# A change to a kernel

A Trainium2 kernel in raw Bass. Each change is traced through the code before it is run; then its result is given, and at the end why.

## The inputs

From the reference program:

~~~python
kernel_name = 'mk_prb_d1_jaxref_r4_fc8c6e'
_drawn_inputs = setup_inputs
def setup_inputs(seed: int=0):
    np.random.seed(seed)
    _w = jnp.asarray
    def _L0_attn_setup():
        import jax, jax.numpy as jnp
        import numpy as np
        H = 16
        D_IN = 512
        D_H = D_IN // H
        key = jax.random.key(seed)
        k1, k2, k3 = jax.random.split(key, 3)
        b, L = (2, 512)
        x = jax.random.normal(k1, (b, L, D_IN), dtype=jnp.float32)
        W_qkv = jax.random.normal(k2, (3 * D_IN, D_IN), dtype=jnp.float32) * D_IN ** (-0.5)
        W_o = jax.random.normal(k3, (D_IN, D_IN), dtype=jnp.float32) * D_IN ** (-0.5)
        return {'x': x, 'W_qkv': W_qkv, 'W_o': W_o}
    _L0_attn_in = _L0_attn_setup()
    def _L0_ffn_setup():
        import jax, jax.numpy as jnp
        import numpy as np
        EPS = 1e-06
        Q_B = 128.0
        def layer_norm(x):
            mean = jnp.mean(x, axis=-1, keepdims=True)
            var = jnp.var(x, axis=-1, keepdims=True)
            return (x - mean) / jnp.sqrt(var + EPS)
        def absmax_quant(x):
            gamma = jnp.max(jnp.abs(x), axis=-1, keepdims=True)
            x_hat = jnp.clip(x * Q_B / gamma, -Q_B + EPS, Q_B - EPS)
            return x_hat * gamma / Q_B
        def ternarize_weights(w):
            gamma = jnp.mean(jnp.abs(w))
            return jnp.sign(jnp.round(w / (gamma + EPS))) * gamma
        def bitlinear(x, w):
            xn = layer_norm(x)
            x_hat = xn + jax.lax.stop_gradient(absmax_quant(xn) - xn)
            w_hat = w + jax.lax.stop_gradient(ternarize_weights(w) - w)
            return jnp.einsum('bsd,od->bso', x_hat, w_hat)
        key = jax.random.key(seed)
        k1, k2, k3 = jax.random.split(key, 3)
        B, S, D = (4, 512, 512)
        x = jax.random.normal(k1, (B, S, D), dtype=jnp.float32)
        w_fc = jax.random.normal(k2, (4 * D, D), dtype=jnp.float32) / np.sqrt(D)
        w_proj = jax.random.normal(k3, (D, 4 * D), dtype=jnp.float32) / np.sqrt(4 * D)
        return {'x': x, 'w_fc': w_fc, 'w_proj': w_proj}
    _L0_ffn_in = _L0_ffn_setup()
    _d = {'L0_attn_x': _L0_attn_in['x'], 'L0_attn_W_qkv': _L0_attn_in['W_qkv'], 'L0_attn_W_o': _L0_attn_in['W_o'], 'L0_ffn_w_fc': _L0_ffn_in['w_fc'], 'L0_ffn_w_proj': _L0_ffn_in['w_proj']}
    _x0 = _d['L0_attn_x']
    _d['L0_attn_x'] = jax.random.normal(jax.random.fold_in(jax.random.key(seed), 1), (8, 1024, 512), dtype=_x0.dtype)
    del _x0
    return _d
def setup_inputs(seed=0):
    import zlib
    import numpy as np
    out = dict(_drawn_inputs(seed))
    spreads = {}
    factors = {}
    for name, (base, spread) in spreads.items():
        noise = np.random.default_rng([zlib.crc32(name.encode()), seed]).standard_normal(out[name].shape)
        drawn = base * np.exp(spread * noise) if base else spread * noise
        out[name] = jnp.asarray(drawn.astype(out[name].dtype))
    for name, factor in factors.items():
        out[name] = (out[name] * factor).astype(out[name].dtype)
    return out
~~~

## The kernel

This version passes the check below. Parts that the changes do not touch are left out, as marked.

~~~python
from contextlib import ExitStack
import concourse.bass as bass
from concourse import mybir
F32 = mybir.dt.float32
F32R = mybir.dt.float32r
F16 = mybir.dt.float16
ALU = mybir.AluOpType
ACT = mybir.ActivationFunctionType
AX = mybir.AxisListType
P = 128
B, L, D = 8, 1024, 512
H, DH = 16, 32
F = 4 * D
E3 = 3 * D
CD = D // P
CF = F // P
EPS_LN = 1e-5
EPS_BIT = 1e-6
TOP = 1024.0
QKV_TOP = 8.0
BANK = 512
TT = 512
STEPS = B * L // TT
UNITS1 = CF // 2
THIRDS = E3 // BANK
K_ROWS = 48
V_ROW = 32
AUG_UNIT = 2.0 ** 15
HG = 4
GROUPS = B * H // HG
KT_N = L // P
UNITS = 2 * KT_N
STACK = 3 * DH
AUG = STACK + 2
HEAD = L * DH
POOLED = (6, 5)
ADDS = sum(POOLED) - 2
def lin(g, k, c=0):
    if isinstance(g, int):
        return k * g + c
    r, a, o = g
    return r * (a * k) + (o * k + c)
def shift(g, d):
    return g + d if isinstance(g, int) else (g[0], g[1], g[2] + d)
def wait(eng, sem, value):
    if not isinstance(value, int) or value > 0:
        eng.wait_ge(sem, value)
def weight_stage(nc, W_qkv, W_o, w_fc, w_proj, keep):
    n_w = F * D
    with ExitStack() as ctx:
        sb = lambda name, shape, dt=F32: ctx.enter_context(nc.sbuf_tensor(name, shape, dt))
        sem = lambda name: ctx.enter_context(nc.semaphore(name))
# ... lines 53 to 65 left out
        ps = ctx.enter_context(nc.psum_tensor("weight_psum", [P, 4, BANK], F32))
        ps16 = ctx.enter_context(nc.psum_tensor("weight_psum16", [P, 3, 2 * BANK], F16))
        psw = ctx.enter_context(nc.psum_tensor("colsum_psum", [P, BANK], F32))
# ... lines 69 to 77 left out
        S = keep["scal"]
# ... lines 79 to 81 left out
        def _(sp):
            sp.dma_start(wqkv[:], W_qkv.rearrange("(j p) d -> p j d", p=P)).then_inc(ld["qkv"], 16)
            sp.dma_start(wfc[:], w_fc.rearrange("(j p) d -> p j d", p=P)).then_inc(ld["fc"], 16)
            sp.dma_start(wproj[:], w_proj.rearrange("(j p) f -> p j f", p=P)).then_inc(ld["proj"], 16)
            sp.dma_start(wo[:], W_o.rearrange("(j p) d -> p j d", p=P)).then_inc(ld["o"], 16)
# ... lines 87 to 108 left out
        def _(dve):
            count = [0]
            def link(ins):
                count[0] += 1
                ins.then_inc(step, 1)
                dve.wait_ge(step, count[0])
# ... lines 115 to 118 left out
            link(nc.vector.tensor_scalar(S["unscale"], total[:, 0:1], 1e-30, 1.0 / TOP, ALU.max, ALU.mult))
            nc.vector.reciprocal(S["scale"], S["unscale"]).then_inc(scaled, 1)
            dve.wait_ge(scaled, 1)
            link(nc.vector.tensor_scalar(S["vscale"], S["unscale"], TOP / QKV_TOP, None, ALU.mult))
            link(nc.vector.tensor_tensor(S["escale"], S["vscale"], S["vscale"], ALU.mult))
            link(nc.vector.tensor_scalar(S["escale"], S["escale"], DH ** -0.5, None, ALU.mult))
            def low_parts():
                for u, (c, j) in enumerate(u32):
                    dve.wait_ge(hi_out, u + 1)
                    cols = slice(j * BANK, (j + 1) * BANK)
                    nc.vector.scalar_tensor_tensor(keep["wl"][:, c, cols], ps[:, u % 4, :], S["scale"],
                                                   keep["wh"][:, c, cols], ALU.mult, ALU.subtract).then_inc(free32, 1)
            def ternary(k, name, rows, out, thr0, gamma):
                dve.wait_ge(ld[name], 16)
                flat = rows[:].rearrange("p a b -> p (a b)")
                if k == 1:
                    nc.vector.tensor_reduce(part[:, k:k + 1], rows[:], axis=AX.XY, op=ALU.add,
                                            apply_absolute_value=True).then_inc(parts, 1)
                dve.wait_ge(reduced, k + 1)
                link(nc.vector.tensor_scalar(gamma, total[:, k:k + 1], 1.0 / n_w, None, ALU.mult))
                link(nc.vector.tensor_scalar(thr[:, thr0:thr0 + 1], gamma, EPS_BIT, 0.5, ALU.add, ALU.mult))
                link(nc.vector.tensor_scalar(thr[:, thr0 + 1:thr0 + 2], thr[:, thr0:thr0 + 1], -1.0, None, ALU.mult))
                tern_rows = out[:].rearrange("p a b -> p (a b)")
                link(nc.vector.tensor_scalar(tern_rows, flat, thr[:, thr0 + 1:thr0 + 2], None, ALU.is_lt))
                nc.vector.scalar_tensor_tensor(tern_rows, flat, thr[:, thr0:thr0 + 1], tern_rows,
                                               ALU.is_gt, ALU.subtract).then_inc(tern, 1)
# ... lines 145 to 148 left out
            link(nc.vector.reciprocal(S["inv1"], S["gamma1"]))
            link(nc.vector.tensor_scalar(S["ninv1"], S["inv1"], -1.0, None, ALU.mult))
            nc.vector.tensor_tensor(S["gamma12"], S["gamma1"], S["gamma2"], ALU.mult)
            dve.wait_ge(ld["o"], 16)
# ... lines 153 to 173 left out
            def unit16(u, tiles):
                wait(pe, out16, u - 2)
                for r, tile in enumerate(tiles):
                    last = nc.tensor.transpose(ps16[:, u % 3, r * P:(r + 1) * P], tile, id16[:])
                last.then_inc(full16, 1)
# ... lines 179 to 196 left out
        def _(act):
            act.wait_ge(scaled, 1)
            for u, (c, j) in enumerate(u32):
                act.wait_ge(full32, u + 1)
                nc.scalar.activation(keep["wh"][:, c, j * BANK:(j + 1) * BANK], ps[:, u % 4, :], ACT.Copy,
                                     scale=S["scale"]).then_inc(hi_out, 1)
            act.wait_ge(ld["proj"], 16)
            nc.scalar.activation(t2[:], wproj[:], ACT.Abs, accum_out=part[:, 2:3]).then_inc(proj_part, 1)
# ... lines 205 to 212 left out
            for c in range(CD):
                act.wait_ge(wo_full, c + 1)
                nc.scalar.activation(keep["woh"][:, c, :], ps[:, c, :], ACT.Copy, scale=wo_scale[:, 0:1]).then_inc(wo_hi, 1)
def token_stage(nc, x, stack_dram, v_dram, yx_dram, keep):
    x_v = x.rearrange("(t p i) d -> t p i d", p=P, i=4)
# ... lines 218 to 220 left out
    with ExitStack() as ctx:
        sb = lambda name, shape, dt=F32: ctx.enter_context(nc.sbuf_tensor(name, shape, dt))
        sem = lambda name: ctx.enter_context(nc.semaphore(name))
# ... lines 224 to 241 left out
        psA = ctx.enter_context(nc.psum_tensor("psA", [P, 4, BANK], F32))
        psB = ctx.enter_context(nc.psum_tensor("psB", [P, 2, BANK], F32))
        psC = ctx.enter_context(nc.psum_tensor("psC", [P, 2, BANK], F32))
# ... lines 245 to 249 left out
        x2_ready, t_full, xh_ready, xl_ready = sem("x2_ready"), sem("t_full"), sem("xh_ready"), sem("xl_ready")
        a_full, g_ready, sq_ready = sem("a_full"), sem("g_ready"), sem("sq_ready")
        hh_ready, hl_ready = sem("hh_ready"), sem("hl_ready")
        g_added, sq_added = sem("g_added"), sem("sq_added")
# ... lines 254 to 257 left out
        S = keep["scal"]
        block = ctx.enter_context(nc.Block())
        last_adds = UNITS1 - 1
        PS = 9
        VS = 6
        qkv_of = [(0,), (1, 2), (3,), (4, 5), (6,), (7, 8), (9,), (10, 11)]
        def steps(eng, body):
            body(0, 0, True)
            body(1, 1, True)
            with eng.Fori(1, STEPS // 2 - 1) as n:
                body((n, 2, 0), 0, True)
                body((n, 2, 1), 1, True)
            body(STEPS - 2, 0, True)
            body(STEPS - 1, 1, False)
        def turn(t, k):
            return k * (t // 2) if isinstance(t, int) else t[0] * k + (t[2] // 2) * k
        def at(t):
            return t if isinstance(t, int) else t[0] * t[1] + t[2]
        def batch(t):
            return t // 2 if isinstance(t, int) else t[0] + t[2] // 2
        @block.sync
        def _(sp):
            sp.dma_start(xs[:, 0], x_v[0]).then_inc(x_loaded[0], 16)
            def body(t, s, has_next):
                if has_next:
                    nxt = shift(t, 1)
                    wait(sp, y_stored[1 - s], turn(nxt, 16))
                    sp.dma_start(xs[:, 1 - s], x_v[at(nxt)]).then_inc(x_loaded[1 - s], 16)
                for i in range(4):
                    sp.wait_ge(b_out, lin(t, 12, 3 * i + 3))
                    rows = P if s == 0 else K_ROWS
                    sp.dma_start(stack_v[batch(t)][s * P:s * P + rows, i, :],
                                 stack[0:rows, i % 2].rearrange("p j k d -> p (j k d)")).then_inc(stack_stored[i % 2], 16)
                    if s == 1:
                        sp.dma_start(v_v[batch(t)][V_ROW:P, i, :], vrow[V_ROW:P, i % 2, :]).then_inc(v_stored[i % 2], 16)
                sp.wait_ge(y_ready, lin(t, 4, 4))
                sp.dma_start(yx_v[at(t)], xs[:, s]).then_inc(y_stored[s], 16)
# ... lines 295 to 300 left out
        def _(pool):
            def norm(t, s):
                k = [0]
                def link(ins):
                    k[0] += 1
                    ins.then_inc(pool_step, 1)
                    pool.wait_ge(pool_step, lin(t, PS, k[0]))
# ... lines 308 to 319 left out
            def body(t, s, has_next):
                for j in range(1, UNITS1):
                    pool.wait_ge(g_ready, lin(t, UNITS1, j + 1))
                    if j == 1:
                        wait(pool, st_full, lin(t, 1))
                    else:
                        pool.wait_ge(g_added, lin(t, last_adds, j - 1))
                    nc.gpsimd.tensor_tensor(gacc[:], g[:, 0, :] if j == 1 else gacc[:], g[:, j % 4, :],
                                            ALU.add).then_inc(g_added, 1)
                pool.wait_ge(g_added, lin(t, last_adds, last_adds))
                nc.gpsimd.tensor_tensor(gacc[:, 0:BANK], gacc[:, 0:BANK], gacc[:, BANK:2 * BANK], ALU.add).then_inc(g_folded, 1)
                if has_next:
                    norm(shift(t, 1), 1 - s)
                pool.wait_ge(var_ready, lin(t, 1, 1))
                nc.gpsimd.tensor_tensor(st[:, 5, :], st[:, 4, :], keep["powers"][:, 0:4], ALU.pow).then_inc(rs_ready, 1)
# ... lines 335 to 337 left out
        def _(dve):
# ... lines 339 to 348 left out
            def normed(t, s):
                dve.wait_ge(pool_step, lin(t, PS, PS))
                dve.wait_ge(mv_ready, lin(t, 1, 1))
                wait(dve, t_full, lin(t, 4))
                for i in range(4):
                    last = nc.vector.tensor_scalar(x2[:, i, :], xs[:, s, i, :], mv[:, i, 0:1], sm[:, 6, i:i + 1],
                                                   ALU.subtract, ALU.mult)
                last.then_inc(x2_ready, 1)
            def low_qkv(t, s, u):
                i, third = divmod(u, THIRDS)
                heads = slice(third * (BANK // DH), (third + 1) * (BANK // DH))
                dve.wait_ge(b_hi, lin(t, 12, u + 1))
                dve.wait_ge(pool_step, lin(t, PS, PS))
                nc.vector.scalar_tensor_tensor(stack[:, i % 2, heads, 2, :],
                                               psB[:, u % 2, :].rearrange("p (j d) -> p j d", d=DH), rc[:, s, i:i + 1],
                                               stack[:, i % 2, heads, 0, :], ALU.mult, ALU.subtract).then_inc(b_out, 1)
            def low(t, s, chunks):
                for c in chunks:
                    dve.wait_ge(xh_ready, lin(t, 4, c + 1))
                    nc.vector.tensor_tensor(xl[:, s, c, :], psB[:, c % 2, :], xh[:, s, c, :],
                                            ALU.subtract).then_inc(xl_ready, 1)
            def add_square(t, j):
                dve.wait_ge(sq_ready, lin(t, UNITS1, j + 1))
                if j == 1:
                    wait(dve, st_full, lin(t, 1))
                else:
                    dve.wait_ge(sq_added, lin(t, last_adds, j - 1))
                nc.vector.tensor_tensor(sqacc[:], sq[:, 0, :] if j == 1 else sqacc[:], sq[:, j % 2, :],
                                        ALU.add).then_inc(sq_added, 1)
            def fold_squares(t):
                dve.wait_ge(sq_added, lin(t, last_adds, last_adds))
                nc.vector.tensor_tensor(sqacc[:, 0:BANK], sqacc[:, 0:BANK], sqacc[:, BANK:2 * BANK],
                                        ALU.add).then_inc(sq_folded, 1)
            def body(t, s, has_next):
                wait(dve, y_full, lin(t, 4))
                for j in range(UNITS1):
                    dve.wait_ge(g_ready, lin(t, UNITS1, j + 1))
                    pair = slice(2 * j, 2 * j + 2)
                    gj = g[:, j % 4, :].rearrange("p (a b) -> p a b", a=2)
                    nc.vector.tensor_scalar(hh[:, pair, :], gj, S["inv1"], None, ALU.mult).then_inc(hh_ready, 1)
                    if j >= 2:
                        add_square(t, j - 1)
                    dve.wait_ge(hh_ready, lin(t, UNITS1, j + 1))
                    nc.vector.scalar_tensor_tensor(hl[:, pair, :], gj, S["inv1"], hh[:, pair, :],
                                                   ALU.mult, ALU.subtract).then_inc(hl_ready, 1)
                    for u in qkv_of[j][:1]:
                        low_qkv(t, s, u)
                    if j == 5 and has_next:
                        stats(shift(t, 1), 1 - s)
                    if j == UNITS1 - 1:
                        add_square(t, j)
                        fold_squares(t)
                    for u in qkv_of[j][1:]:
                        low_qkv(t, s, u)
                k = [0]
                def link(ins):
                    k[0] += 1
                    ins.then_inc(st_step, 1)
                    dve.wait_ge(st_step, lin(t, VS, k[0]))
                dve.wait_ge(st_full, lin(t, 1, 1))
                nc.vector.tensor_scalar(st[:, 0:2, :], psB[:, 0, 0:8].rearrange("p (a b) -> p a b", a=2),
                                        1.0 / F, None, ALU.mult).then_inc(st_out, 1)
                dve.wait_ge(st_out, lin(t, 1, 1))
                mean, ms, var, var_eps, rs, rv, ratio = (st[:, j, :] for j in (0, 1, 2, 4, 5, 3, 6))
                link(nc.vector.tensor_tensor(var, mean, mean, ALU.mult))
                link(nc.vector.tensor_tensor(var, ms, var, ALU.subtract))
                link(nc.vector.tensor_scalar(var, var, 0.0, None, ALU.max))
                nc.vector.tensor_scalar(var_eps, var, EPS_BIT, None, ALU.add).then_inc(var_ready, 1)
                link(nc.vector.reciprocal(rv, var))
                nc.vector.tensor_scalar(mean, mean, S["ninv1"], None, ALU.mult)
                link(nc.vector.tensor_tensor(ratio, var, rv, ALU.mult))
                dve.wait_ge(rs_ready, lin(t, 1, 1))
                link(nc.vector.scalar_tensor_tensor(st[:, 7, :], rs, S["gamma12"], ratio, ALU.mult, ALU.mult))
                for i in range(4):
                    dve.wait_ge(y_full, lin(t, 4, i + 1))
                    if i:
                        dve.wait_ge(y_ready, lin(t, 4, i))
                    else:
                        wait(dve, y_ready, lin(t, 4))
                    nc.vector.scalar_tensor_tensor(cen, keep["colsum"][:], st[:, 0, i:i + 1],
                                                   psC[:, i % 2, :], ALU.mult, ALU.add).then_inc(cen_ready, 1)
                    dve.wait_ge(cen_ready, lin(t, 4, i + 1))
                    nc.vector.scalar_tensor_tensor(xs[:, s, i, :], cen, st[:, 7, i:i + 1], xs[:, s, i, :],
                                                   ALU.mult, ALU.add).then_inc(y_ready, 1)
                    if i == 0 and has_next:
                        normed(shift(t, 1), 1 - s)
                    if i in (1, 2) and has_next:
                        low(shift(t, 1), 1 - s, (2 * i - 2, 2 * i - 1))
            stats(0, 0)
            normed(0, 0)
# ... lines 439 to 441 left out
        def _(act):
            def high(t, s, chunks):
                for c in chunks:
                    act.wait_ge(t_full, lin(t, 4, c + 1))
                    nc.scalar.copy(xh[:, s, c, :], psB[:, c % 2, :]).then_inc(xh_ready, 1)
            def square(t, j):
                act.wait_ge(g_ready, lin(t, UNITS1, j + 1))
                if j >= 2:
                    act.wait_ge(sq_added, lin(t, last_adds, max(j - 2, 1)))
                else:
                    wait(act, sq_added, lin(t, last_adds))
                nc.scalar.activation(sq[:, j % 2, :], g[:, j % 4, :], ACT.Square).then_inc(sq_ready, 1)
            def evacuate(t, s, u):
# ... lines 455 to 462 left out
                act.wait_ge(pool_step, lin(t, PS, PS))
                rows = psB[:, u % 2, :].rearrange("p (j d) -> p j d", d=DH)
                nc.scalar.activation(stack[:, i % 2, heads, 0:2, :],
                                     rows.unsqueeze(2).to_broadcast([P, BANK // DH, 2, DH]), ACT.Copy,
                                     scale=rc[:, s, i:i + 1])
                if s == 0:
                    nc.scalar.activation(stack[:, i % 2, heads, 3, :], rows, ACT.Copy,
                                         scale=rc[:, s, i:i + 1]).then_inc(b_hi, 1)
                else:
                    nc.scalar.activation(vrow[:, i % 2, cols], psB[:, u % 2, :], ACT.Copy,
                                         scale=rc[:, s, i:i + 1]).then_inc(b_hi, 1)
            def body(t, s, has_next):
                for j in range(UNITS1):
                    act.wait_ge(a_full, lin(t, UNITS1, j + 1))
                    if j >= 4:
                        act.wait_ge(hl_ready, lin(t, UNITS1, j - 3))
                        act.wait_ge(g_added, lin(t, last_adds, max(j - 4, 1)))
                    else:
                        wait(act, hl_ready, lin(t, UNITS1, j - 3))
                        wait(act, g_added, lin(t, last_adds, j - 3))
                    nc.scalar.activation(g[:, j % 4, :], psA[:, 2 * (j % 2):2 * (j % 2) + 2, :], ACT.Gelu,
                                         scale=S["gamma1"]).then_inc(g_ready, 1)
                    if j:
                        square(t, j - 1)
                    for u in qkv_of[j][:1]:
                        evacuate(t, s, u)
                    if j == UNITS1 - 1:
                        square(t, j)
                    for u in qkv_of[j][1:]:
                        evacuate(t, s, u)
                if has_next:
                    high(shift(t, 1), 1 - s, range(CD))
            high(0, 0, range(CD))
            steps(act, body)
        @block.tensor
        def _(pe):
            def transposes(t, s, chunks, first=False):
                pe.wait_ge(x2_ready, lin(t, 1, 1))
                for c in chunks:
                    if c >= 2:
                        pe.wait_ge(xl_ready, lin(t, 4, c - 1))
                    elif c == 0 and not first:
                        pe.wait_ge(st_out, lin(t, 1))
                    elif c == 1 and not first:
                        pe.wait_ge(b_out, lin(t, 12))
                    for i in range(4):
# ... lines 509 to 511 left out
            def project_qkv(t, s, u):
                i, third = divmod(u, THIRDS)
                wait(pe, b_out, lin(t, 12, u - 1))
                cols = slice(third * BANK, (third + 1) * BANK)
                terms = [(xx, ww, c) for c in range(CD) for xx, ww in ((xh, "wh"), (xh, "wl"), (xl, "wh"))]
                for k, (xx, ww, c) in enumerate(terms):
                    last = nc.tensor.matmul(psB[:, u % 2, :], xx[:, s, c, i * P:(i + 1) * P], keep[ww][:, c, cols],
                                            start=(k == 0), stop=(k == len(terms) - 1))
                last.then_inc(b_full, 1)
# ... lines 521 to 527 left out
                                                acc[:, i * P:(i + 1) * P], keep["ones32"][:, 0:1], start=True, stop=True)
                last.then_inc(st_full, 1)
            def body(t, s, has_next):
                pe.wait_ge(xl_ready, lin(t, 4, 4))
                for j in range(UNITS1):
                    wait(pe, g_ready, lin(t, UNITS1, j - 1))
                    for b in range(2):
                        f = 2 * j + b
                        for c in range(CD):
                            w = keep["t1T"][:, c, f * P:(f + 1) * P]
                            for k, xx in enumerate((xh, xl)):
                                last = nc.tensor.matmul(psA[:, 2 * (j % 2) + b, :], w, xx[:, s, c, :],
                                                        start=(c == 0 and k == 0), stop=(c == CD - 1 and k == 1))
                    last.then_inc(a_full, 1)
                    for u in qkv_of[j]:
                        project_qkv(t, s, u)
                for i in range(4):
                    wait(pe, cen_ready, lin(t, 4, i - 1))
                    for f in range(CF):
                        if i == 0 and f % 2 == 0:
                            pe.wait_ge(hl_ready, lin(t, UNITS1, f // 2 + 1))
                        for k, h in enumerate((hh, hl)):
                            last = nc.tensor.matmul(psC[:, i % 2, :], h[:, f, i * P:(i + 1) * P],
                                                    keep["t2T"][:, f, :], start=(f == 0 and k == 0),
                                                    stop=(f == CF - 1 and k == 1))
                    last.then_inc(y_full, 1)
                    if i == 0:
                        hidden_sums(t)
                    elif i < 3 and has_next:
                        transposes(shift(t, 1), 1 - s, (2 * i - 2, 2 * i - 1))
            transposes(0, 0, range(CD), first=True)
            steps(pe, body)
DEN_STEPS = tuple(KT_N - n + 1 for n in POOLED)
X_LATE = 13
PER_GROUP = 2 * KT_N * HG
COLLECT = {5: (1, 1), 13: (0, 0)}
INVERT = {7: (1, 1), 15: (0, 0)}
SPREAD = {7: (1, 1), 15: (0, 0)}
NORMALISE = {2: (1, 0), 9: (1, 1)}
STORE = {3: (1, 0), 10: (1, 1)}
DEN = {1: (1, 1, 0), 2: (1, 1, 1), 3: (1, 1, 2), 4: (1, 1, 3), 10: (0, 0, 0), 11: (0, 0, 1), 12: (0, 0, 2)}
DEN_OUT = {5: (1, 1), 13: (0, 0)}
QK_LOAD = {0: 0, 3: 1, 6: 2, 9: 3}
ONES_LOAD = 12
ROWS_AT = 14
TILES = B * L // TT
HIGH_AT = 0
LOW_AT = 1
PROJECT_AT = 2
AHEAD = 4
def attention_output_stage(nc, stack_dram, v_dram, ot_dram, den_dram, yx_dram, out, keep):
    per_head = 2 * KT_N
    wide = 4 * DH
    flat = stack_dram.rearrange("b t e -> b (t e)")
    v_flat = v_dram.rearrange("b t e -> b (t e)")
    v_first = (2 * H * L) * DH - (L - TT) * E3
    ot_v = ot_dram.rearrange("(b g) f p q -> b f p g q", g=HG)
    yx_v = yx_dram.rearrange("(t i p) d -> t p i d", p=P, i=4)
    out_v = out.rearrange("b l d -> (b l) d").rearrange("(t i p) d -> t p i d", p=P, i=4)
    with ExitStack() as ctx:
        sb = lambda name, shape, dt=F32: ctx.enter_context(nc.sbuf_tensor(name, shape, dt))
        sem = lambda name: ctx.enter_context(nc.semaphore(name))
        qT = sb("q_stackT", [P, 4, HG, L], F16)
        kT = sb("k_stackT", [P, 4, HG, L], F16)
        v = sb("v_rows", [P, 2, HG, KT_N, DH])
        pr = sb("probs", [P, 8, HG, BANK])
        acc = sb("probs_sum", [P, 2, HG, BANK])
        oraw = sb("out_raw", [P, 2, BANK])
        den = sb("denominators", [P, BANK])
        few = sb("denominators_once", [P, 2, HG * BANK // P])
        rfew = sb("inverses_once", [P, 2, HG * BANK // P])
        rden = sb("inverse_denominators", [P, 2, BANK])
        on = sb("out_normed", [P, 2, BANK])
        mx = sb("half_maxima", [P, 2, HG, KT_N, 2])
        nm = sb("negated_maxima", [P, HG * KT_N])
        rows = sb("maxima_rows", [HG * KT_N, 2, P], F16)
        ones = sb("unit_rows", [2, HG * L], F16)
        psXS = ctx.enter_context(nc.psum_tensor("scores_for_maxima_and_scores", [P, 6, BANK], F32))
        psX, psS = psXS[:, 0:3], psXS[:, 3:6]
        psO = ctx.enter_context(nc.psum_tensor("outputs", [P, BANK], F32))
        psM = ctx.enter_context(nc.psum_tensor("misc", [P, BANK], F32))
# ... lines 609 to 611 left out
        x_full, max_done, nm_ready = sem("max_scores_full"), sem("max_done"), sem("negated_maxima_ready")
        a_full, high_rows, rows_ready = sem("maxima_transposed"), sem("maxima_rows_hi"), sem("maxima_rows_ready")
        aug_loaded = sem("maxima_loaded")
        s_full, exp_done, pv_done = sem("scores_full"), sem("exp_done"), sem("pv_done")
        added = sem("probs_added")
# ... lines 617 to 631 left out
        def bank(g, k):
            return (PER_GROUP * g + k) % 3
        def bank_free(g, k):
            return PER_GROUP * g + k - 2
        def slot(g, n):
            return g % n if isinstance(g, int) else g[2] % n
        def turn(g, k):
            return k * (g // 2) if isinstance(g, int) else g[0] * (2 * k) + (g[2] // 2) * k
        def at(g):
            return g if isinstance(g, int) else g[0] * g[1] + g[2]
        def batch(g):
            return g // 4 if isinstance(g, int) else g[0] + g[2] // 4
        def groups(eng, body):
            body(-2, range(X_LATE, UNITS))
            body(-1, range(UNITS))
            for g in range(GROUPS):
                body(g, range(UNITS))
        def adds(g, hf, j):
            return lin(g, ADDS, hf * (POOLED[0] - 1) + j)
        def product_bank(n):
            return n % 3 if n < 4 else n % 6
        def product_bank_free(n):
            return next((k + 1 for k in range(n - 1, -1, -1) if product_bank(k) == product_bank(n)), 0)
        def halves(t, i=3):
            return 4 * t + i + 1 if t < 2 else t + 7
        def exists(g):
            return not isinstance(g, int) or 0 <= g < GROUPS
        def due(table, g, w):
            if w not in table:
                return None
            back, *rest = table[w]
            owner = shift(g, -back)
            return (owner, *rest) if exists(owner) and exists(g) else None
        def maxima(g, w):
            ahead, first = (1, w + UNITS - X_LATE) if w < X_LATE else (2, w - X_LATE)
            n = shift(g, ahead)
            return [(n, 4 * first + k) for k in range(4)] if exists(n) else [None] * 4
        @block.sync
        def _(sp):
            def load_qk(n, h):
                rows_of = flat[batch(n)]
                wait(sp, s_full, lin(n, PER_GROUP, -3 * PER_GROUP))
                for dst, section, begin in ((kT, H * L * wide, 0), (qT, 0, DH)):
                    first = section + (slot(n, 4) * HG + h) * L * wide + begin
                    sp.dma_start_transpose(dst[:, slot(n, 4), h, :],
                                           rows_of[first:first + L * wide].rearrange("(r c) -> r c", c=wide)
                                           ).then_inc(qk_loaded[slot(n, 2)][h], 16)
            def load_ones(n):
                for h in range(HG):
                    sp.wait_ge(qk_loaded[slot(n, 2)][h], turn(n, 32) + 32)
                sp.dma_start(kT[STACK:AUG, slot(n, 4)].rearrange("a h l -> a (h l)"), ones[:]).then_inc(ones_loaded[slot(n, 2)], 16)
            def load_v(n):
                v_rows_of = v_flat[batch(n)]
                wait(sp, pv_done, lin(n, UNITS, 1 - UNITS))
                first = v_first + slot(n, 4) * HG * HEAD
                sp.dma_start(v[:, slot(n, 2)].rearrange("p h i d -> p h (i d)"),
                             v_rows_of[first:first + HG * HEAD].rearrange("(h p x) -> p h x", h=HG, p=P)
                             ).then_inc(v_loaded[slot(n, 2)], 16)
            def load_maxima(n):
                sp.wait_ge(rows_ready, lin(n, 1, 1))
                for a in range(2):
                    sp.dma_start(qT[STACK + a:STACK + a + 1, slot(n, 4)].rearrange("a h (t c) -> a (h t) c", c=P),
                                 rows[:, a, :]).then_inc(aug_loaded, 16)
            def collect(g, hf):
                sp.wait_ge(d_out, lin(g, 2, hf + 1))
                sp.dma_start(den_dram[0][hf], den[0:P:P // HG, :]).then_inc(den_stored, 16)
                sp.wait_ge(den_stored, lin(g, 32, 16 * hf + 16))
                sp.dma_start(few[:, hf, :], den_dram[0][hf].rearrange("h (a x) -> (h a) x", a=P // HG)).then_inc(few_loaded, 16)
            def spread(g, hf):
                sp.wait_ge(inverted, lin(g, 2, hf + 1))
                sp.dma_start(den_dram[1][hf].rearrange("h (a x) -> (h a) x", a=P // HG), rfew[:, hf, :]).then_inc(inv_stored, 16)
                sp.wait_ge(inv_stored, lin(g, 32, 16 * hf + 16))
                for h in range(HG):
                    sp.dma_start(rden[32 * h:32 * h + 32, hf, :],
                                 den_dram[1][hf][h:h + 1, :].to_broadcast([32, BANK])).then_inc(inv_loaded, 16)
            def load_out_tile(t):
                if t >= 2:
                    sp.wait_ge(ot_lo, halves(t - 2))
                if t >= TILES - 2:
                    sp.wait_ge(ot_stored[t % 2], 16 * GROUPS)
                sp.dma_start(ot[t % 2], ot_v[t // 2][t % 2]).then_inc(ot_loaded[t % 2], 16)
            def load_sum(t):
                if t == 2:
                    sp.wait_ge(pv_done, UNITS * GROUPS)
                    sp.wait_ge(added, ADDS * GROUPS)
                if t == 2 + min(POOLED):
                    sp.wait_ge(d_full, 2 * GROUPS)
                if t >= 10:
                    sp.wait_ge(out_stored[t % AHEAD], 16 * ((t - 8) // AHEAD + 1))
                sp.dma_start(y[t], yx_v[t]).then_inc(y_loaded[t % AHEAD], 16)
            def store_sum(t):
                sp.wait_ge(summed, 4 * t + 4)
                sp.dma_start(out_v[t], y[t]).then_inc(out_stored[t % AHEAD], 16)
            def store_ot(g, hf):
                sp.wait_ge(on_ready, lin(g, 2, hf + 1))
                sp.dma_start(ot_dram[at(g)][hf], on[:, hf, :]).then_inc(ot_stored[hf], 16)
            def body(g, units):
                for w in units:
                    if w in QK_LOAD and exists(shift(g, 2)):
                        load_qk(shift(g, 2), QK_LOAD[w])
                    if w == 2 and exists(shift(g, 1)):
                        load_v(shift(g, 1))
                    if w == ONES_LOAD and exists(shift(g, 2)):
                        load_ones(shift(g, 2))
                    if w == ROWS_AT and exists(shift(g, 1)):
                        load_maxima(shift(g, 1))
                    if due(STORE, g, w):
                        store_ot(*due(STORE, g, w))
                    if due(COLLECT, g, w):
                        collect(*due(COLLECT, g, w))
                    if due(SPREAD, g, w):
                        spread(*due(SPREAD, g, w))
                    if g == GROUPS - 2 and w == 10:
                        sp.wait_ge(s_full, PER_GROUP * (GROUPS - 2))
                        for t in range(2):
                            load_out_tile(t)
                            load_sum(t)
            for h in range(HG):
                load_qk(0, h)
            sp.wait_ge(ones_set, 1)
            load_ones(0)
            groups(sp, body)
            load_out_tile(2)
            load_sum(2)
            load_sum(3)
            store_ot(GROUPS - 1, 0)
            collect(GROUPS - 1, 1)
            for t in range(TILES):
                if t + 3 < TILES:
                    load_out_tile(t + 3)
                if t + AHEAD < TILES:
                    sp.wait_ge(summed, 4 * t + 4)
                    load_sum(t + AHEAD)
                store_sum(t)
                if t == 1:
                    spread(GROUPS - 1, 1)
                if t == 2:
                    store_ot(GROUPS - 1, 1)
            for k in range(AHEAD):
                sp.wait_ge(out_stored[k], 16 * (TILES // AHEAD))
        @block.gpsimd
        def _(pool):
            def add(g, hf, j):
                if j == 1:
                    wait(pool, d_full, lin(g, 2, hf - 1))
                pool.wait_ge(exp_done, lin(g, PER_GROUP, HG * (8 * hf + j + 1)))
                if j > 1:
                    pool.wait_ge(added, adds(g, hf, j - 1))
                nc.gpsimd.tensor_tensor(acc[:, hf], pr[:, 0] if j == 1 else acc[:, hf], pr[:, j],
                                        ALU.add).then_inc(added, 1)
            def normalise(g, hf):
                pool.wait_ge(inv_loaded, lin(g, 128, 64 * hf + 64))
                pool.wait_ge(oraw_out, lin(g, 2, hf + 1))
                wait(pool, ot_stored[hf], lin(g, 16))
                nc.gpsimd.tensor_tensor(on[:, hf, :], oraw[:, hf, :], rden[:, hf, :], ALU.mult).then_inc(on_ready, 1)
            def body(g, units):
                for w in units:
                    if exists(g) and 1 <= w % 8 < POOLED[w // 8]:
                        add(g, w // 8, w % 8)
                    if due(NORMALISE, g, w):
                        normalise(*due(NORMALISE, g, w))
            groups(pool, body)
            for hf in range(2):
                normalise(GROUPS - 1, hf)
        @block.scalar
        def _(act):
            def exp(g, w, h):
                act.wait_ge(s_full, lin(g, PER_GROUP, HG * w + h + 1))
                if h == 0:
                    j, q = w % 8, w // 8 - 1
                    wait(act, pv_done, lin(g, UNITS, w - 7))
                    if j < POOLED[q]:
                        wait(act, added, adds(shift(g, min(q, 0)), q % 2, max(j, 1)))
                    else:
                        wait(act, d_full, lin(g, 2, q + 1))
                nc.scalar.activation(pr[:, w % 8, h, :], psS[:, bank(g, HG * w + h), :], ACT.Exp,
                                     scale=keep["scal"]["escale"]).then_inc(exp_done, 1)
            def high_tile(t):
                act.wait_ge(ot_loaded[t % 2], 16 * (t // 2 + 1))
                wait(act, full, 4 * t - 4)
                nc.scalar.copy(oth[t % 2], ot[t % 2]).then_inc(ot_hi, 1)
            def high_part(t, i):
                act.wait_ge(ot_loaded[t], 16)
                cols = slice(i * P, (i + 1) * P)
                nc.scalar.copy(oth[t][:, :, cols], ot[t][:, :, cols]).then_inc(ot_hi, 1)
            def out_raw(g, hf):
                act.wait_ge(pv_done, lin(g, UNITS, 8 * hf + 8))
                wait(act, on_ready, lin(g, 2, hf - 1))
                nc.scalar.copy(oraw[:, hf, :], psO[:]).then_inc(oraw_out, 1)
            def denominators(g, hf):
                act.wait_ge(d_full, lin(g, 2, hf + 1))
                wait(act, den_stored, lin(g, 32, 16 * hf))
                nc.scalar.copy(den[:], psM[:]).then_inc(d_out, 1)
            def body(g, units):
                if not exists(g):
                    return
                for w in units:
                    for h in range(HG):
                        exp(g, w, h)
                        if h == 0 and due(DEN_OUT, g, w):
                            denominators(*due(DEN_OUT, g, w))
                    if w == 0 and exists(shift(g, -1)):
                        out_raw(shift(g, -1), 1)
                    if w == 8:
                        out_raw(g, 0)
                    if g == GROUPS - 1 and HIGH_AT <= w < HIGH_AT + 8:
                        high_part((w - HIGH_AT) // 4, (w - HIGH_AT) % 4)
            groups(act, body)
            out_raw(GROUPS - 1, 1)
            for t in range(2, TILES):
                high_tile(t)
                if t == 2:
                    denominators(GROUPS - 1, 1)
        @block.vector
        def _(dve):
            def maximum(n, r):
                dve.wait_ge(x_full, lin(n, PER_GROUP, r + 1))
                h, t, kh = r // per_head, r % per_head // 2, r % 2
                if r == 0:
                    wait(dve, nm_ready, lin(n, 1, -1))
                nc.vector.tensor_reduce(mx[:, slot(n, 2), h, t, kh:kh + 1], psX[:, bank(n, r), :], axis=AX.X, op=ALU.max).then_inc(max_done, 1)
            def negate(n):
                dve.wait_ge(max_done, lin(n, PER_GROUP, PER_GROUP))
                wait(dve, a_full, lin(n, 1))
                nc.vector.tensor_reduce(nm[:], mx[:, slot(n, 2)].rearrange("p h t k -> p (h t) k"), axis=AX.X, op=ALU.max,
                                        negate=True).then_inc(nm_ready, 1)
            def split_rows(n):
                dve.wait_ge(a_full, lin(n, 1, 1))
                wait(dve, aug_loaded, lin(n, 32))
                nc.vector.tensor_scalar(rows[:, 0, :], psM[0:HG * KT_N, 0:P], 1.0 / AUG_UNIT, None, ALU.mult).then_inc(high_rows, 1)
                dve.wait_ge(high_rows, lin(n, 1, 1))
                nc.vector.scalar_tensor_tensor(rows[:, 1, :], psM[0:HG * KT_N, 0:P], 1.0 / AUG_UNIT, rows[:, 0, :],
                                               ALU.mult, ALU.subtract).then_inc(rows_ready, 1)
            def invert(g, hf):
                dve.wait_ge(few_loaded, lin(g, 32, 16 * hf + 16))
                wait(dve, inv_stored, lin(g, 32, 16 * hf - 16))
                nc.vector.reciprocal(rfew[:, hf, :], few[:, hf, :]).then_inc(inverted, 1)
            def low_tile(t):
                dve.wait_ge(ot_hi, halves(t))
                nc.vector.tensor_tensor(otl[t % 2], ot[t % 2], oth[t % 2], ALU.subtract).then_inc(ot_lo, 1)
            def low_part(t, i):
                dve.wait_ge(ot_hi, halves(t, i))
                cols = slice(i * P, (i + 1) * P)
                nc.vector.tensor_tensor(otl[t][:, :, cols], ot[t][:, :, cols], oth[t][:, :, cols],
                                        ALU.subtract).then_inc(ot_lo, 1)
            def add_row(t, i):
                dve.wait_ge(y_loaded[t % AHEAD], 16 * (t // AHEAD + 1))
                dve.wait_ge(full, 4 * t + i + 1)
                nc.vector.scalar_tensor_tensor(y[t][:, i, :], psXS[:, product_bank(4 * t + i), :], keep["scal"]["oscale"],
                                               y[t][:, i, :], ALU.mult, ALU.add).then_inc(summed, 1)
            def body(g, units):
                for w in units:
                    if g == GROUPS - 1 and LOW_AT <= w < LOW_AT + 8:
                        low_part((w - LOW_AT) // 4, (w - LOW_AT) % 4)
                    if g == GROUPS - 1 and w >= PROJECT_AT + 3 and (w - PROJECT_AT) % 3 == 0:
                        add_row(0, (w - PROJECT_AT) // 3 - 1)
                    for k, x in enumerate(maxima(g, w)):
                        if x:
                            maximum(*x)
                        if k == 0 and w == X_LATE and exists(shift(g, 1)):
                            negate(shift(g, 1))
                        if k == 0 and due(INVERT, g, w):
                            invert(*due(INVERT, g, w))
                        if k == 1 and w == ROWS_AT and exists(shift(g, 1)):
                            split_rows(shift(g, 1))
            nc.vector.memset(ones[:], AUG_UNIT).then_inc(ones_set, 1)
            groups(dve, body)
            for t in range(1, TILES):
                add_row(t, 0)
                if t + 1 < TILES:
                    low_tile(t + 1)
                if t == 2:
                    invert(GROUPS - 1, 1)
                for i in range(1, 4):
                    add_row(t, i)
        @block.tensor
        def _(pe):
            def in_columns(out, stationary, moving, start, stop):
                for q in range(0, P, 32):
                    last = nc.tensor.matmul(out[q:q + 32, :], stationary[:, q:q + 32], moving, start=start, stop=stop)
                return last
            def scores(g, w, h):
                hf, i = divmod(w, KT_N)
                wait(pe, exp_done, bank_free(g, HG * w + h))
                if w == 0 and h == 0:
                    pe.wait_ge(aug_loaded, lin(g, 32, 32))
                    pe.wait_ge(ones_loaded[slot(g, 2)], turn(g, 16) + 16)
                in_columns(psS[:, bank(g, HG * w + h), :], kT[0:AUG, slot(g, 4), h, i:L:KT_N],
                           qT[0:AUG, slot(g, 4), h, hf * BANK:(hf + 1) * BANK], True, True).then_inc(s_full, 1)
            def outputs(g, w):
                hf, i = divmod(w, KT_N)
                pe.wait_ge(exp_done, lin(g, PER_GROUP, HG * (w + 1)))
                if w == 0:
                    pe.wait_ge(v_loaded[slot(g, 2)], turn(g, 16) + 16)
                if i == 0:
                    wait(pe, oraw_out, lin(g, 2, hf))
                for h in range(HG):
                    last = nc.tensor.matmul(psO[32 * h:32 * h + 32, :], v[:, slot(g, 2), h, i, :], pr[:, w % 8, h, :],
                                            start=(i == 0), stop=(i == KT_N - 1))
                last.then_inc(pv_done, 1)
            def max_scores(n, r):
                h, t, kh = r // per_head, r % per_head // 2, r % 2
                if r % per_head == 0:
                    pe.wait_ge(qk_loaded[slot(n, 2)][h], turn(n, 32) + 32)
                wait(pe, max_done, bank_free(n, r))
                in_columns(psX[:, bank(n, r), :], qT[0:STACK, slot(n, 4), h, t * P:(t + 1) * P],
                           kT[0:STACK, slot(n, 4), h, kh * BANK:(kh + 1) * BANK], True, True).then_inc(x_full, 1)
            def maxima_rows(g):
                n = shift(g, 1)
                pe.wait_ge(nm_ready, lin(n, 1, 1))
                if exists(g):
                    pe.wait_ge(d_out, lin(g, 2, 1))
                nc.tensor.transpose(psM[0:HG * KT_N, 0:P], nm[:], keep["id32"][:]).then_inc(a_full, 1)
            def denominators(g, hf, k):
                if k == 0:
                    pe.wait_ge(exp_done, lin(g, PER_GROUP, HG * KT_N * (hf + 1)))
                    if hf == 0:
                        wait(pe, d_out, lin(g, 2))
                    elif isinstance(g, int) and g == GROUPS - 1:
                        pe.wait_ge(d_out, lin(g, 2, 1))
                    else:
                        pe.wait_ge(rows_ready, lin(g, 1, 2))
                steps = DEN_STEPS[hf]
                part = pr[:, POOLED[hf] + k] if k < steps - 1 else acc[:, hf]
                if k == steps - 1:
                    pe.wait_ge(added, adds(g, hf, POOLED[hf] - 1))
                for h in range(HG):
                    last = nc.tensor.matmul(psM[32 * h:32 * h + 32, :], keep["ones32"][:, 0:32], part[:, h, :],
                                            start=(k == 0), stop=(k == steps - 1))
                if k == steps - 1:
                    last.then_inc(d_full, 1)
            def body(g, units):
                for w in units:
                    x = maxima(g, w)
                    prev = (g, w - 1) if w else (shift(g, -1), UNITS - 1)
                    for k, h in enumerate((0, 1, 2)):
                        if exists(g):
                            scores(g, w, h)
                        if x[k] and k < 2:
                            max_scores(*x[k])
                        if k < 2:
                            project_in(g, w, k)
                    if due(DEN, g, w):
                        denominators(*due(DEN, g, w))
                    if w == ROWS_AT and exists(shift(g, 1)):
                        maxima_rows(g)
                    if exists(g) and exists(prev[0]):
                        outputs(*prev)
                    if x[2]:
                        max_scores(*x[2])
                    project_in(g, w, 2)
                    if exists(g):
                        scores(g, w, 3)
                    if x[3]:
                        max_scores(*x[3])
                    project_in(g, w, 3)
            def project(t, i, k):
                n = 4 * t + i
                if k == 0:
                    pe.wait_ge(ot_lo, halves(t, i))
                    wait(pe, summed, product_bank_free(n))
                    if n < 3:
                        pe.wait_ge(max_done, PER_GROUP * GROUPS)
                c, term = divmod(k, 3)
                oo, ww = ((oth, "woh"), (oth, "wol"), (otl, "woh"))[term]
# ... lines 997 to 1001 left out
            def project_in(g, w, q):
                m = 4 * (w - PROJECT_AT) + q
                if g == GROUPS - 1 and 0 <= m < 12 * CD:
                    project(0, m // 12, m % 12)
            groups(pe, body)
            outputs(GROUPS - 1, UNITS - 1)
            for k in range(DEN_STEPS[1] - 1):
                denominators(GROUPS - 1, 1, k)
            for t in range(1, TILES):
                for i in range(4):
                    if t == 1 and i == 2:
                        denominators(GROUPS - 1, 1, DEN_STEPS[1] - 1)
                    for k in range(3 * CD):
                        project(t, i, k)
def build(nc, x, W_qkv, W_o, w_fc, w_proj, out):
    stack_dram = nc.dram_tensor("stack_scratch", (B, TT + 4 * K_ROWS, 4 * E3), F16).ap()
    v_dram = nc.dram_tensor("v_scratch", (B, TT, E3), F32).ap()
    yx_dram = nc.dram_tensor("x_plus_ffn_scratch", (B * L, D), F32).ap()
    ot_dram = nc.dram_tensor("attention_scratch", (GROUPS, 2, P, BANK), F32).ap()
    den_dram = nc.dram_tensor("denominators_scratch", (2, 2, HG, BANK), F32).ap()
    with ExitStack() as ctx:
        sb = lambda name, shape, dt=F32: ctx.enter_context(nc.sbuf_tensor(name, shape, dt))
# ... lines 1024 to 1027 left out
        scalars = sb("scalars", [P, 10])
        names = ("scale", "unscale", "gamma1", "gamma2", "inv1", "ninv1", "gamma12", "vscale", "escale", "oscale")
        keep["scal"] = {k: scalars[:, j:j + 1] for j, k in enumerate(names)}
        with ExitStack() as weights:
            wsb = lambda name, shape, dt: weights.enter_context(nc.sbuf_tensor(name, shape, dt))
# ... lines 1033 to 1040 left out
_INS = ["L0_attn_x", "L0_attn_W_qkv", "L0_attn_W_o", "L0_ffn_w_fc", "L0_ffn_w_proj"]
def kernel(**inputs):
# ... lines 1043 to 1047 left out
    for name in _INS:
        a = np.ascontiguousarray(inputs[name])
        arrays[f"in_{name}"] = a
        args.append(nc.dram_tensor(f"in_{name}", a.shape, mybir.dt.from_np(a.dtype), kind="ExternalInput").ap())
    out = nc.dram_tensor("out_0", (B, L, D), F32, kind="ExternalOutput").ap()
    build(nc, *args, out)
    r = run_bass_kernel_spmd(nc, [arrays], core_ids=[0])
    return r.results[0]["out_0"]
~~~

## The check

Each version is built for the chip and then run in the instruction-level simulator with its race detector on. The run must end, and the outputs must be finite and agree with the reference within bounds. A version can fail by a data race, a semaphore race, a deadlock, NaN or inf, wrong values, a read of memory that it has not written, or a refusal by the build. The simulator fills memory that was never written with NaN and refuses most reads of bytes that still belong to an earlier tile.

## Change 1, to the kernel above

~~~diff
--- before.py
+++ after.py
@@ -561,10 +561,10 @@
 X_LATE = 13
 PER_GROUP = 2 * KT_N * HG
 COLLECT = {5: (1, 1), 13: (0, 0)}
-INVERT = {7: (1, 1), 15: (0, 0)}
-SPREAD = {7: (1, 1), 15: (0, 0)}
-NORMALISE = {2: (1, 0), 9: (1, 1)}
-STORE = {3: (1, 0), 10: (1, 1)}
+INVERT = {10: (1, 1), 2: (1, 0)}
+SPREAD = {10: (1, 1), 2: (1, 0)}
+NORMALISE = {4: (1, 0), 12: (1, 1)}
+STORE = {6: (1, 0), 15: (1, 1)}
 DEN = {1: (1, 1, 0), 2: (1, 1, 1), 3: (1, 1, 2), 4: (1, 1, 3), 10: (0, 0, 0), 11: (0, 0, 1), 12: (0, 0, 2)}
 DEN_OUT = {5: (1, 1), 13: (0, 0)}
 QK_LOAD = {0: 0, 3: 1, 6: 2, 9: 3}
@@ -814,6 +814,10 @@
                 act.wait_ge(ot_loaded[t], 16)
                 cols = slice(i * P, (i + 1) * P)
                 nc.scalar.copy(oth[t][:, :, cols], ot[t][:, :, cols]).then_inc(ot_hi, 1)
+            def split_rows(n):
+                act.wait_ge(a_full, lin(n, 1, 1))
+                wait(act, aug_loaded, lin(n, 32))
+                nc.scalar.activation(rows[:, 0, :], psM[0:HG * KT_N, 0:P], ACT.Copy, scale=1.0 / AUG_UNIT).then_inc(high_rows, 1)
             def out_raw(g, hf):
                 act.wait_ge(pv_done, lin(g, UNITS, 8 * hf + 8))
                 wait(act, on_ready, lin(g, 2, hf - 1))
@@ -823,11 +827,15 @@
                 wait(act, den_stored, lin(g, 32, 16 * hf))
                 nc.scalar.copy(den[:], psM[:]).then_inc(d_out, 1)
             def body(g, units):
-                if not exists(g):
-                    return
                 for w in units:
+                    if not exists(g):
+                        if w == ROWS_AT and exists(shift(g, 1)):
+                            split_rows(shift(g, 1))
+                        continue
                     for h in range(HG):
                         exp(g, w, h)
+                        if h == 2 and w == ROWS_AT and exists(shift(g, 1)):
+                            split_rows(shift(g, 1))
                         if h == 0 and due(DEN_OUT, g, w):
                             denominators(*due(DEN_OUT, g, w))
                     if w == 0 and exists(shift(g, -1)):
@@ -855,10 +863,9 @@
                 wait(dve, a_full, lin(n, 1))
                 nc.vector.tensor_reduce(nm[:], mx[:, slot(n, 2)].rearrange("p h t k -> p (h t) k"), axis=AX.X, op=ALU.max,
                                         negate=True).then_inc(nm_ready, 1)
-            def split_rows(n):
+            def low_rows(n):
+                wait(dve, aug_loaded, lin(n, 32))
                 dve.wait_ge(a_full, lin(n, 1, 1))
-                wait(dve, aug_loaded, lin(n, 32))
-                nc.vector.tensor_scalar(rows[:, 0, :], psM[0:HG * KT_N, 0:P], 1.0 / AUG_UNIT, None, ALU.mult).then_inc(high_rows, 1)
                 dve.wait_ge(high_rows, lin(n, 1, 1))
                 nc.vector.scalar_tensor_tensor(rows[:, 1, :], psM[0:HG * KT_N, 0:P], 1.0 / AUG_UNIT, rows[:, 0, :],
                                                ALU.mult, ALU.subtract).then_inc(rows_ready, 1)
@@ -892,8 +899,8 @@
                             negate(shift(g, 1))
                         if k == 0 and due(INVERT, g, w):
                             invert(*due(INVERT, g, w))
-                        if k == 1 and w == ROWS_AT and exists(shift(g, 1)):
-                            split_rows(shift(g, 1))
+                        if k == 2 and w == ROWS_AT and exists(shift(g, 1)):
+                            low_rows(shift(g, 1))
             nc.vector.memset(ones[:], AUG_UNIT).then_inc(ones_set, 1)
             groups(dve, body)
             for t in range(1, TILES):
~~~

### Trace

1. The diff, hunk by hunk.
- Four tables move. `INVERT` and `SPREAD` become `{10: (1, 1), 2: (1, 0)}`, `NORMALISE` `{4: (1, 0), 12: (1, 1)}`, `STORE` `{6: (1, 0), 15: (1, 1)}`. They touch `few`, `rfew`, `rden`, `on`, `den_dram[1]` and semaphores `inverted`, `inv_stored`, `inv_loaded`, `on_ready`, `ot_stored`.
- ACT gains `split_rows`: it reads `psM[0:32, 0:128]`, writes `rows[:, 0, :]`, increments `high_rows`.
- ACT's `body` runs it at w=14 after `exp(g, 14, 2)`, and also for the group -1.
- DVE's `split_rows` becomes `low_rows`, which writes only `rows[:, 1, :]`.
- DVE calls it at k == 2 instead of k == 1.

2. `due` by hand for the new `INVERT`. It forms `owner = shift(g, -back)` and returns it only if `exists(owner) and exists(g)`. `GROUPS` is 8*16/4 = 32.
- g=0: w=2 and w=10 have owner -1, so nothing.
- g=1: w=2 gives (0,0), w=10 gives (0,1).
- g=16: (15,0), then (15,1).
- g=31: (30,0), then (30,1).
The old entry `15: (0, 0)` gave (31,0) inside g=31. The new entry would need g=32, but `for g in range(GROUPS)` stops at 31.

3. Question: does a tail issue `invert(31, 0)` and `spread(31, 0)`? After `groups(dve, body)` the DVE loop holds only `if t == 2: invert(GROUPS - 1, 1)`. After `groups(sp, body)` SP holds `store_ot(GROUPS - 1, 0)`, `collect(GROUPS - 1, 1)`, `spread(GROUPS - 1, 1)` and `store_ot(GROUPS - 1, 1)`. Neither tail contains the (31, 0) call. Both tails are printed, so the pair is lost for the last group's first half.

4. Semaphore values at the end. Each `spread` makes four DMAs with `.then_inc(inv_loaded, 16)`, 64 in all. Owners 0 to 30 with two halves make 62 spreads, so `inv_loaded` reaches 3968.
- Pool's tail `for hf in range(2): normalise(GROUPS - 1, hf)` starts with `pool.wait_ge(inv_loaded, lin(g, 128, 64 * hf + 64))`, which is 31*128 + 64 = 4032 for hf=0.
- `on_ready` therefore stays at 62, from the normalises of owners 0 to 30.
- SP's tail `store_ot(31, 0)` waits on `on_ready` for 2*31 + 1 = 63.
- SP's next spread, (31,1), which alone could raise `inv_loaded` to 4032, lies behind that `store_ot` in SP's program order. Even reached, it would wait on `inverted` for 64, and DVE issues only 63 inverts.
So Pool waits on SP and SP on Pool. DVE's `invert(31, 1)` also starves, since it needs `few_loaded` 31*32 + 32 = 1024 and `collect(31, 1)` sits behind the blocked store.

5. Question: does another engine release the pair? `inv_loaded` is incremented only in `spread`, `on_ready` only in `normalise`, among the printed lines. Both calls are on SP and Pool. Lines 609 to 631 partly left out are in the allocation area; the call sites in the tails are shown. The hang stands.

6. Whether a race comes earlier through the moved tables. `few[:, 0]` is rewritten by `collect(g, 0)` at w=13. SP has by then passed `spread(g-1, 0)` at w=2, whose `sp.wait_ge(inverted, lin(g, 2, hf + 1))` puts the reader first. For `few[:, 1]`, `collect(g-1, 1)` at w=5 follows `spread(g-2, 1)` of the previous group's w=10. `rfew[:, hf]` is covered by `wait(dve, inv_stored, lin(g, 32, 16 * hf - 16))`.

7. `rden[:, hf]` and `den_dram[1][hf]` have no wait of their own in `spread`. `spread(g, 0)` now runs in group g+1 at w=2. SP passed `store_ot(g-1, 0)` in group g at w=6, which waits on `on_ready` for (g-1, 0), and that normalise waited for `inv_loaded` and read `rden`. For half 1, `spread(g, 1)` in group g+1 at w=10 follows `store_ot(g-1, 1)` in group g at w=15. Ordered in both halves.

8. `few_loaded` is one semaphore for both halves, and the Trainium skill's DMA page warns about two DMAs in flight sharing one semaphore. Can the second collect's increments satisfy the first half's wait? SP issues `collect(g, 1)` at w=5 only after `spread(g, 0)` at w=2 has waited for `inverted`, that is, after the first invert. And `collect(g+1, 0)` at w=13 follows `spread(g, 1)` at w=10. No overlap.

9. `oraw`. `out_raw(g, 0)` at w=8 waits on `on_ready` 2g - 1, the normalise of (g-1, 0) at Pool's w=4. `out_raw(g-1, 1)` at w=0 of group g waits for 2g - 2, the normalise of (g-2, 1) at w=12 of group g-1. The reuse is covered. Pool's w=4 normalise needs SP's w=2 spread, which needs DVE's w=2 invert of denominators collected at w=13 before; no wait there looks forward past w=8, so mid-run no cycle forms.

10. ACT's `split_rows` at w=14. It sits after `exp(g, 14, 2)`, which needs `s_full` 64g + 59; PE issues `scores(g, 14, 2)` before `maxima_rows`. PE's transpose needs `nm_ready` from DVE's w=13 negate and `d_out` from ACT's w=13. PE afterwards needs `exp_done` for w=13 only, already issued on ACT. No cycle. For g=-1 the new branch issues `split_rows(0)`; g=-2 has shift -1 and issues none, matching DVE.

11. PSUM on `psM`: ACT reads, then DVE reads after `dve.wait_ge(high_rows, lin(n, 1, 1))`, so the two readers of that bank, a pairing the Trainium skill's PSUM page says collides, are apart. PE's next write waits on `rows_ready` in `denominators` for half 1. For `rows`, both writers wait `aug_loaded` 32n, so the DMAs of the previous maxima have read it. DVE at k == 2 follows a `maximum` whose scores PE issues without needing `rows_ready`. Scale-and-copy from PSUM to fp16 SBUF is legal on ACT.

12. Weighing. The split of the row work and the mid-run table moves close. The lost `invert(31, 0)`/`spread(31, 0)` does not: it happens on every schedule, leaving `inv_loaded` at 3968 against 4032 and `on_ready` at 62 against 63. The forecast is a run that proceeds through the groups and then hangs in the tail, with Pool in its last normalise and SP in `store_ot(31, 0)`.

Verdict before the run: it deadlocks (chance of passing: 2 in 100).

### Result

The version deadlocked.

~~~text
DeadlockException: Deadlock detected!
simulate(): machine quiescent with 6 timeline(s) still parked — deadlock:
  Core 0: SP waits for PL, PL waits for SP.
  The program has branches, so an instruction said to be still to come may never run.
  Core 0: SP is stuck at I-7540 (DMACopy, kernel.py:727): out_normed_ready (Sem191) is 62 and must be >= 63. PL I-8762 (TensorTensor, kernel.py:786) would add 1, but comes 1 instruction after I-8761, where PL is stuck; 1 more instruction would add to it.
  Core 0: PL is stuck at I-8761 (EventSemaphore, just before kernel.py:786): inverses_loaded (Sem187) is 3968 and must be >= 4032. SP I-7560 (DMACopy, kernel.py:705) would add 16, but comes 10 instructions after I-7540, where SP is stuck; 3 more instructions would add to it.
  Core 0: ACT is stuck at I-14369 (EventSemaphore, just before kernel.py:812): ot_loaded1 (Sem195) is 16 and must be >= 32. SP I-7546 (DMACopy, kernel.py:712) would add 16, but comes 3 instructions after I-7540, where SP is stuck; 6 more instructions would add to it.
  Core 0: PE is stuck at I-43996 (EventSemaphore, just before kernel.py:1005): ot_lo_ready (Sem205) is 9 and must be >= 10. DVE I-18988 (TensorTensor, kernel.py:878) would add 1, but DVE is stuck at it; 12 more instructions would add to it.
  Core 0: DVE is stuck at I-18988 (TensorTensor, kernel.py:878): ot_hi_ready (Sem204) is 9 and must be >= 10. ACT I-14370 (TensorCopy, kernel.py:812) would add 1, but comes 1 instruction after I-14369, where ACT is stuck; 12 more instructions would add to it.
~~~

## Trying a fix

Steps 3 and 4 found this fault: `due` never yields owner 31, half 0, and neither tail does. Pool's 3968 against 4032 and SP's 62 against 63 follow. Both missing calls belong directly after `groups`, where the old w=15 entries put them in program order.

~~~diff
--- before.py
+++ after.py
@@ -752,4 +752,5 @@
             load_ones(0)
             groups(sp, body)
+            spread(GROUPS - 1, 0)
             load_out_tile(2)
             load_sum(2)
@@ -904,4 +905,5 @@
             nc.vector.memset(ones[:], AUG_UNIT).then_inc(ones_set, 1)
             groups(dve, body)
+            invert(GROUPS - 1, 0)
             for t in range(1, TILES):
                 add_row(t, 0)
~~~

The invert raises `inverted` to 63 and the spread `inv_loaded` to 4032, so Pool can give `on_ready` 63 before SP's `store_ot(31, 0)`. `collect(31, 0)` at w=13 feeds the invert, and `store_ot(30, 0)` at w=6 protects `rden[:, 0]`. Both tails regain their former order. The remaining risk is a hazard in the moved tables or the row split that the detector has yet to report; the counts speak against one. Chance of passing: 93 in 100.

The patched version passed the check.

The pass confirms that the two tail calls end the deadlock and that no race lay hidden behind it in this run; the patched version was not run on a chip. The patch cures the fault and keeps the moved tables and the split row work. For the last owner's half 0, the invert and the spread stay at their former place in program order. No other printed place needs mending.

## Why change 1 failed

The rule comes from the code and the message: a wait beyond every reachable increment never ends. Before the change, the entries `15: (0, 0)` had owner offset 0, so they issued both calls inside group 31 and no tail call was needed for half 0. A chip runs the same waits, so by the code it would hang too (not run).

The trace in hindsight. The forecast was right. Steps 2 to 4 decided it.

Step 10 is false in "needs `exp_done` for w=13 only": `scores(g, 14, 3)` needs 64g + 57, that is `exp(g, 14, 0)`, still issued before `split_rows`.

Step 11's "PE's next write waits on `rows_ready` in `denominators` for half 1" fails for the first maxima: that write is `denominators(0, 0, 0)`, and `scores(0, 0, 0)` covers it with `aug_loaded` 32.

Step 12's "Pool in its last normalise" is false: it stops in half 0, the first of the two tail calls.

The patched version's pass supports, in the simulator, the conclusions on table moves and split rows. No deciding step rested on left-out lines.

To carry over. When a schedule table entry moves from the owner's own group to the next one, check the drain code after the loop for the last owner's call on every engine that takes part, and count each tail wait against the increments left.
